# A change to a kernel

A Trainium2 kernel in Tile for eight cores. Each change is traced through the code before it is run; then its result is given, and at the end why.

## The inputs

From the reference program:

~~~python
kernel_name = 'mk_flamingo_gated_d1_seqx_r4_6d0349'
~~~

The reference program's inputs, by name, type and shape, before any split over the cores:

~~~text
x: bfloat16 [4, 512, 256]
ctx_1024: bfloat16 [4, 1024, 256]
g_xattn: bfloat16 [1]
g_ffn: bfloat16 [1]
L0_xattn_Wq: bfloat16 [256, 256]
L0_xattn_bq: bfloat16 [256]
L0_xattn_Wk: bfloat16 [256, 256]
L0_xattn_bk: bfloat16 [256]
L0_xattn_Wv: bfloat16 [256, 256]
L0_xattn_bv: bfloat16 [256]
L0_xattn_Wo: bfloat16 [256, 256]
L0_xattn_bo: bfloat16 [256]
L0_ffn_gate_w: bfloat16 [256, 8]
L0_ffn_gate_b: bfloat16 [8]
L0_ffn_sw1: bfloat16 [1, 256, 512]
L0_ffn_sb1: bfloat16 [1, 512]
L0_ffn_sw2: bfloat16 [1, 256, 256]
L0_ffn_sb2: bfloat16 [1, 256]
L0_ffn_rw1: bfloat16 [8, 256, 512]
L0_ffn_rb1: bfloat16 [8, 512]
L0_ffn_rw2: bfloat16 [8, 256, 256]
L0_ffn_rb2: bfloat16 [8, 256]
~~~

## The kernel

This version passes the check below.

~~~python
import numpy as np
import concourse.bass as bass
from concourse import mybir
from concourse.libnrt import (
    PhysicalAddress,
    get_dma_mask_from_physical,
    logical_to_physical_core_id,
)
BF = mybir.dt.bfloat16
FP = mybir.dt.float32
FR = mybir.dt.float32r
HF = mybir.dt.float16
AF = mybir.ActivationFunctionType
ALU = mybir.AluOpType
P = 128
NE = 9
def input_shard_spec():
    return {
        "x": (("core_a", "core_b"), "hbm", None),
        "ctx_1024": (("core_a", "core_b"), None, None),
    }
def kernel(tc, ins, outs):
    nc = tc.nc
    out = outs[0].rearrange("b s d -> (b s) d")
    with (
        tc.tile_pool(name="const", bufs=1) as cp,
        tc.tile_pool(name="work", bufs=2) as wp,
        tc.tile_pool(name="ptp", bufs=4) as ptp,
        tc.tile_pool(name="ps_o", bufs=1, space=bass.MemoryType.PSUM) as ps_o,
        tc.tile_pool(name="ps_w", bufs=3, space=bass.MemoryType.PSUM) as ps_w,
        tc.manual_schedule(),
    ):
        body(tc, nc, ins, out, cp, wp, ptp, ps_o, ps_w)
def body(tc, nc, ins, out, cp, wp, ptp, ps_o, ps_w):
    ps_s = None
    def bank(shape, dt=FP):
        return ps_w.tile(shape, dt, tag="w", name="w")
    def const(shape, dt, name):
        return cp.tile(shape, dt, name=name)
    row = lambda n: ins[n].rearrange("(a b) -> a b", a=1)
    half = lambda n: ins[n].rearrange("(c p) d -> p c d", p=P)
    x_sb = const([P, 2, 256], BF, "x_sb")
    wq = const([P, 2, 256], BF, "wq")
    wT = {n: const([P, 2, 256], BF, "wT_" + n) for n in ("Wk", "Wq", "Wv", "Wo")}
    ctxT = const([P, 2, 1024], BF, "ctxT")
    xs = ins["x"][0].rearrange("(h p) d -> p h d", p=P)
    ctx = ins["ctx_1024"][0]
    tload = nc.sync.dma_start_transpose
    nc.sync.dma_start(out=x_sb[:, 0, :], in_=xs[:, 0, :])
    nc.scalar.dma_start(out=wq[:], in_=half("L0_xattn_Wq"))
    tload(out=wT["Wk"][:], in_=ins["L0_xattn_Wk"][:, :])
    tload(out=ctxT[:, :, 0:256], in_=ctx[0:256, :])
    tload(out=wT["Wv"][:], in_=ins["L0_xattn_Wv"][:, :])
    tload(out=ctxT[:, :, 256:512], in_=ctx[256:512, :])
    tload(out=ctxT[:, :, 512:1024], in_=ctx[512:1024, :])
    nc.sync.dma_start(out=x_sb[:, 1, :], in_=xs[:, 1, :])
    tload(out=wT["Wo"][:], in_=ins["L0_xattn_Wo"][:, :])
    gts = const([P, 2], BF, "gts")
    nc.scalar.dma_start(out=gts[:, 0:1], in_=row("g_xattn").to_broadcast([P, 1]))
    nc.scalar.preload_act_table(AF.Exp)
    ident32 = const([P, P], FP, "ident32")
    ident = const([P, P], BF, "ident")
    identh = const([P, P], HF, "identh")
    hm8 = const([P, 8], FP, "hm8")
    hm = const([P, 4], FP, "hm")
    nc.gpsimd.memset(ident32[:], 1.0)
    nc.gpsimd.affine_select(out=ident32[:], in_=ident32[:], compare_op=ALU.is_equal, fill=0.0, base=0, pattern=[[-1, P]], channel_multiplier=1)
    idle = const([P, 512], BF, "idle")
    nc.vector.memset(idle[:], 0.0)
    brow = const([P, 4, 256], BF, "brow")
    nc.vector.memset(brow[:], 0.0)
    nc.gpsimd.dma_start(out=brow[0:1, 0, :], in_=row("L0_xattn_bq"))
    nc.gpsimd.dma_start(out=brow[0:1, 1, :], in_=row("L0_xattn_bv"))
    nc.gpsimd.memset(hm8[:], 1.0)
    nc.gpsimd.affine_select(out=hm8[:], in_=hm8[:], compare_op=ALU.is_ge, fill=0.0, base=0, pattern=[[-16, 8]], channel_multiplier=1)
    nc.gpsimd.affine_select(out=hm8[:], in_=hm8[:], compare_op=ALU.is_ge, fill=0.0, base=15, pattern=[[16, 8]], channel_multiplier=-1)
    mhalf = const([P, 1], FP, "mhalf")
    nc.vector.memset(mhalf[:], -0.5)
    ebase = const([P, 8], FP, "ebase")
    nc.vector.memset(ebase[:], float(np.e))
    nc.vector.tensor_copy(ident[:], ident32[:])
    nc.vector.tensor_copy(identh[:], ident32[:])
    V = const([P, 8, 16, 17], HF, "V")
    nc.vector.memset(V[:, :, :, 16:17], 1.0)
    b1_pad = const([P, 512], BF, "b1_pad")
    b2_pad = const([P, 256], BF, "b2_pad")
    nc.vector.memset(b1_pad[:], 0.0)
    nc.vector.memset(b2_pad[:], 0.0)
    one0 = lambda n: ident[:, 0:1].to_broadcast([P, n])
    one0h = lambda n: identh[:, 0:1].to_broadcast([P, n])
    b1r = const([P, NE, P], BF, "b1r")
    bot = const([P, 256], HF, "bot")
    cst = const([P, 256], FR, "cst")
    oneR = const([P, P], FR, "oneR")
    gatew = const([P, 2, 8], BF, "gatew")
    w1 = const([P, 2, NE, 512], BF, "w1")
    w2 = const([P, 2, NE, 256], BF, "w2")
    nc.sync.dma_start(out=brow[0:1, 2, :], in_=row("L0_xattn_bo"))
    nc.sync.dma_start(out=gts[:, 1:2], in_=row("g_ffn").to_broadcast([P, 1]))
    nc.sync.dma_start(out=brow[0:1, 3, 0:8], in_=row("L0_ffn_gate_b"))
    nc.sync.dma_start(out=gatew[:], in_=ins["L0_ffn_gate_w"].rearrange("(c p) e -> p c e", p=P))
    nc.sync.dma_start(out=b1_pad[0:8, :], in_=ins["L0_ffn_rb1"][:, :])
    nc.sync.dma_start(out=b1_pad[8:9, :], in_=ins["L0_ffn_sb1"][:, :])
    nc.sync.dma_start(out=b2_pad[0:8, :], in_=ins["L0_ffn_rb2"][:, :])
    nc.sync.dma_start(out=b2_pad[8:9, :], in_=ins["L0_ffn_sb2"][:, :])
    for c in range(2):
        nc.sync.dma_start(out=w1[:, c, 8, :], in_=ins["L0_ffn_sw1"][0][c * P:(c + 1) * P, :])
    for c in range(2):
        nc.sync.dma_start(out=w1[:, c, 0:8, :], in_=ins["L0_ffn_rw1"][:, c * P:(c + 1) * P, :].rearrange("e p f -> p e f"))
    for c in range(2):
        nc.sync.dma_start(out=w2[:, c, 8, :], in_=ins["L0_ffn_sw2"][0][c * P:(c + 1) * P, :])
        nc.sync.dma_start(out=w2[:, c, 0:8, :], in_=ins["L0_ffn_rw2"][:, c * P:(c + 1) * P, :].rearrange("e p f -> p e f"))
    def norm_a(src, safe=False):
        st = wp.tile([P, 6], FP, tag="st", name="st")
        mv = wp.tile([P, 2], FP, tag="mv", name="mv")
        ve = wp.tile([P, 1], FP, tag="ve", name="ve")
        rs = wp.tile([P, 1], FP, tag="rs", name="rs")
        nc.vector.bn_stats(st[:], src)
        nc.vector.bn_aggr(mv[:], st[:])
        nc.vector.tensor_scalar(ve[:], mv[:, 1:2], 1e-5, None, op0=ALU.add)
        if safe:
            nc.scalar.activation(rs[:], ve[:], AF.Sqrt)
            nc.vector.reciprocal(rs[:], rs[:])
        else:
            nc.gpsimd.tensor_tensor(rs[:], ve[:], mhalf[:], op=ALU.pow)
        return mv, rs
    def norm_b(src, dst, mr):
        nc.vector.tensor_scalar(dst, src, mr[0][:, 0:1], mr[1][:], op0=ALU.subtract, op1=ALU.mult)
    woR = wT["Wo"]
    KT = const([P, 2, 1024], HF, "KT")
    QX = const([P, 2, 4, P], HF, "QX")
    QX1 = const([P, 2, 8, P], HF, "QX1")
    xn = const([P, 2, 256], HF, "xn")
    xnT = const([P, 2, 2, P], HF, "xnT")
    def t_wq():
        pt = bank([P, 2, 256], BF)
        for o in range(2):
            for c in range(2):
                nc.tensor.transpose(pt[:, c, o * P:(o + 1) * P], wq[:, o, c * P:(c + 1) * P], ident[:])
        ac_copy(wT["Wq"][:], pt[:])
    Nx = {}
    def t_x(h):
        Nx[h] = norm_a(x_sb[:, h, :])
    def t_x1(h):
        norm_b(x_sb[:, h, :], xn[:, h, :], Nx[h])
    def t_x2(h):
        pt = bank([P, 2, P], HF)
        for c in range(2):
            nc.tensor.transpose(pt[:, c, :], xn[:, h, c * P:(c + 1) * P], identh[:])
        nc.vector.tensor_copy(xnT[:, h, :, :], pt[:])
    def proj_k(m, k0, k1, copy):
        n = (k1 - k0) * P
        pk = bank([P, n])
        for c in range(2):
            nc.tensor.matmul(pk[:], lhsT=wT["Wk"][:, c, m * P:(m + 1) * P], rhs=ctxT[:, c, k0 * P:k1 * P], start=c == 0, stop=c == 1)
        copy(KT[:, m, k0 * P:k1 * P], pk[:])
    Qp = {}
    def proj_q(m, hv, key=0):
        pq = Qp[m, hv, key] = bank([P, P])
        nc.tensor.matmul(pq[:], lhsT=brow[:, 0, m * P:(m + 1) * P], rhs=one0(P), start=True, stop=False)
        for c in range(2):
            nc.tensor.matmul(pq[:], lhsT=wT["Wq"][:, c, m * P:(m + 1) * P], rhs=xnT[:, hv, c, :], start=False, stop=c == 1)
    def expand_q(m, h0, h1, key=0):
        n = h1 - h0
        nc.vector.tensor_tensor(
            QX[:, m, h0:h1, :], Qp[m, 0, key][:].unsqueeze(1).to_broadcast([P, n, P]),
            hm[:, h0:h1].unsqueeze(2).to_broadcast([P, n, P]), op=ALU.mult)
    def expand_act(m, hs, key):
        for h in hs:
            nc.scalar.activation(QX[:, m, h, :], Qp[m, 0, key][:], AF.Copy, scale=hm[:, h:h + 1])
    def expand_q1(m):
        nc.vector.tensor_tensor(
            QX1[:, m, :, :], Qp[m, 1, 0][:].unsqueeze(1).to_broadcast([P, 8, P]),
            hm8[:].unsqueeze(2).to_broadcast([P, 8, P]), op=ALU.mult)
    def proj_v(kt):
        pv = bank([P, 256])
        for c in range(2):
            nc.tensor.matmul(pv[:], lhsT=ctxT[:, c, kt * P:(kt + 1) * P], rhs=wT["Wv"][:, c, :], start=c == 0, stop=c == 1)
        nc.vector.tensor_scalar(
            V[:, kt, :, 0:16], pv[:].rearrange("p (h d) -> p h d", d=16), tg[:, 0:1], None, op0=ALU.mult)
    def order(g):
        hv, r = divmod(g, 16)
        four, r = divmod(r, 8)
        m, i = divmod(r, 4)
        return hv, m, 4 * four + i
    Sb, Pb, Ob = {}, {}, {}
    def score(g):
        hv, m, kt = order(g)
        S = Sb[g] = ps_s.tile([P, 2, 4, P], FP, tag="S", name="S")
        for i in range(2):
            if 16 <= g <= 25:
                nc.tensor.matmul(S[:, i, :, :], lhsT=KT[:, m, kt * P:(kt + 1) * P], rhs=QX1[:, m, 4 * i:4 * i + 4, :], start=True, stop=True)
            else:
                r = slice(64 * i, 64 * i + 64)
                nc.tensor.matmul(S[:, i, :, :], lhsT=KT[r, m, kt * P:(kt + 1) * P], rhs=QX1[r, m, 4 * i:4 * i + 4, :] if hv else QX[r, m, :, :], start=True, stop=True, tile_position=(64 * i, 0))
    def expo(g):
        Pb[g] = ptp.tile([P, 8, P], BF, tag="pt", name="pt")
        nc.scalar.activation(Pb[g][:], Sb.pop(g)[:].rearrange("p a b q -> p (a b) q"), AF.Exp, scale=0.25)
    def pv(g):
        hv, m, kt = order(g)
        if g % 16 == 0:
            Ob[hv] = ps_o.tile([P, 16, 17], FP, tag="O", name="O")
        O, pt = Ob[hv], Pb.pop(g)
        for h in range(8):
            head = m * 8 + h
            nc.tensor.matmul(O[:, head, :], lhsT=pt[:, h, :], rhs=V[:, kt, head, :], start=g % 16 == 0 and h == 0, stop=kt == 7, skip_group_check=True)
    tg = const([P, 2], FP, "tg")
    D = [dict() for _ in range(2)]
    dv_copy = nc.vector.tensor_copy
    ac_copy = nc.scalar.copy
    b1c = const([P, 4, NE], FP, "b1c")
    bvB = const([P, 2, P], HF, "bvB")
    def bias_cols():
        pb = bank([P, 4, NE])
        for f in range(4):
            nc.tensor.matmul(pb[:, f, :], lhsT=b1_pad[:, f * P:(f + 1) * P], rhs=ident[:, 0:NE], start=True, stop=True)
        nc.vector.tensor_copy(b1c[:], pb[:])
        pv_ = bank([P, 2, P])
        for c in range(2):
            nc.tensor.matmul(pv_[:, c, :], lhsT=brow[:, 1, c * P:(c + 1) * P], rhs=one0(P), start=True, stop=True)
        nc.vector.tensor_scalar(bvB[:], pv_[:], tg[:, 0:1], None, op0=ALU.mult)
        nc.vector.tensor_scalar(bot[:], brow[:, 2, :], tg[:, 0:1], None, op0=ALU.mult)
    def out_bias():
        pc = bank([P, 256])
        nc.tensor.matmul(pc[:], lhsT=one0h(P), rhs=bot[:], start=True, stop=False)
        for c in range(2):
            nc.tensor.matmul(pc[:], lhsT=bvB[:, c, :], rhs=woR[:, c, :], start=False, stop=c == 1)
        nc.vector.tensor_copy(cst[:], pc[:])
        nc.vector.tensor_copy(oneR[:], ident32[:, 0:1].to_broadcast([P, P]))
    okt = const([P, 2, 16], BF, "okt")
    cnt = const([1, 1], mybir.dt.int32, "cnt")
    def check_a(hv):
        rc = D[hv]["rc"]
        lo = wp.tile([P, 16], BF, tag="lo", name="lo")
        hi = wp.tile([P, 16], BF, tag="hi", name="hi")
        nc.gpsimd.tensor_scalar(lo[:], rc[:], 1e-30, None, op0=ALU.is_ge)
        nc.gpsimd.tensor_scalar(hi[:], rc[:], 1e30, None, op0=ALU.is_le)
        nc.gpsimd.tensor_tensor(okt[:, hv, :], lo[:], hi[:], op=ALU.mult)
    def check_b():
        pk = bank([1, 32])
        nc.tensor.matmul(pk[:], lhsT=V[:, 0, 0, 16:17], rhs=okt[:].rearrange("p a h -> p (a h)"), start=True, stop=True)
        sm = wp.tile([1, 1], FP, tag="cn", name="cn")
        nc.vector.tensor_reduce(sm[:], pk[:], axis=mybir.AxisListType.X, op=ALU.add)
        nc.vector.tensor_copy(cnt[:], sm[:])
        nc.vector.tensor_scalar(pack[0:1, 512:513], sm[:], 4095.5, None, op0=ALU.is_lt)
    def out_a(hv):
        O = Ob[hv]
        rc = D[hv]["rc"] = wp.tile([P, 16], FP, tag="rc", name="rc")
        nc.vector.reciprocal(rc[:], O[:, :, 16])
        at = D[hv]["at"] = wp.tile([P, 16, 16], HF, tag="at", name="at")
        nc.vector.tensor_tensor(at[:], O[:, :, 0:16], rc[:].unsqueeze(2).to_broadcast([P, 16, 16]), op=ALU.mult)
    def out_b(hv, pa=None):
        pa = bank([P, 2, P], HF) if pa is None else pa
        for c in range(2):
            nc.tensor.transpose(pa[:, c, :], D[hv]["at"][:, 8 * c:8 * c + 8, :].rearrange("p h d -> p (h d)"), identh[:])
        aT = D[hv]["aT"] = wp.tile([P, 2, P], HF, tag="aT", name="aT")
        dv_copy(aT[:], pa[:])
    def out_c0(hv, po=None):
        po = D[hv]["po"] = bank([P, 256]) if po is None else po
        nc.tensor.matmul(po[:], lhsT=ident[:], rhs=x_sb[:, hv, :], start=True, stop=False)
        nc.tensor.matmul(po[:], lhsT=oneR[:], rhs=cst[:], start=False, stop=False)
    def out_c(hv):
        po = D[hv]["po"]
        for c in range(2):
            nc.tensor.matmul(po[:], lhsT=D[hv]["aT"][:, c, :], rhs=woR[:, c, :], start=False, stop=c == 1)
    def out_x(hv, copy):
        D[hv]["x1"] = wp.tile([P, 256], FP, tag="x1", name="x1")
        copy(D[hv]["x1"][:], D[hv]["po"][:])
    def out_n(hv, src="x1", safe=False):
        D[hv]["mr"] = norm_a(D[hv][src][:], safe)
    def out_c2(hv, src="x1"):
        xn2 = D[hv]["xn2"] = wp.tile([P, 256], FP, tag="xn2", name="xn2")
        norm_b(D[hv][src][:], xn2[:], D[hv]["mr"])
    def out_d(hv, names, copies, px=None):
        px = bank([P, 2, P]) if px is None else px
        for c in range(2):
            nc.tensor.transpose(px[:, c, :], D[hv]["xn2"][:, c * P:(c + 1) * P], ident32[:])
        for n, copy in zip(names, copies):
            D[hv][n] = wp.tile([P, 2, P], FR if n == "xR" else HF, tag=n, name=n)
            copy(D[hv][n][:], px[:])
    def gate_a(hv, safe=False, between=(), more=(), pre=None):
        xR = D[hv]["xR"]
        lg = bank([P, 8])
        nc.tensor.matmul(lg[:], lhsT=one0(P), rhs=brow[:, 3, 0:8], start=True, stop=False)
        for c in range(2):
            for f in between[2 * c:2 * c + 2]:
                f()
            nc.tensor.matmul(lg[:], lhsT=xR[:, c, :], rhs=gateR[:, c, :], start=False, stop=c == 1)
        if pre:
            pre()
        more = list(more)
        other = lambda: more.pop(0)() if more else None
        m8 = wp.tile([P, 8], FP, tag="m8", name="m8")
        nc.vector.max(m8[:], lg[:])
        other()
        ld = wp.tile([P, 8], FP, tag="ld", name="ld")
        nc.vector.tensor_scalar(ld[:], lg[:], m8[:, 0:1], None, op0=ALU.subtract)
        ex = wp.tile([P, 8], FP, tag="ex", name="ex")
        if safe:
            nc.scalar.activation(ex[:], ld[:], AF.Exp)
        elif hv:
            nc.scalar.activation(ex[:], ld[:], AF.Tanh, scale=0.5)
        else:
            nc.gpsimd.tensor_tensor(ex[:], ebase[:], ld[:], op=ALU.pow)
        mk = wp.tile([P, 8], FP, tag="mk", name="mk")
        ix = wp.tile([P, 8], mybir.dt.uint32, tag="ix", name="ix")
        nc.vector.max_index(ix[:], m8[:], lg[:])
        other()
        fx = wp.tile([P, 2], FP, tag="fx", name="fx")
        nc.vector.tensor_copy(fx[:], ix[:, 0:2])
        other()
        nc.vector.tensor_scalar(mk[:], iota8[:], fx[:, 0:1], None, op0=ALU.is_equal)
        other()
        nc.vector.scalar_tensor_tensor(mk[:], iota8[:], fx[:, 1:2], mk[:], op0=ALU.is_equal, op1=ALU.add)
        D[hv].update(ex=ex, mk=mk)
    def gate_b(hv, safe=False, more=()):
        ex, mk = D[hv]["ex"], D[hv]["mk"]
        more = list(more)
        other = lambda: more.pop(0)() if more else None
        if hv and not safe:
            de = wp.tile([P, 8], FP, tag="de", name="de")
            nc.vector.tensor_scalar(de[:], ex[:], -1.0, 1.0, op0=ALU.mult, op1=ALU.add)
            other()
            nc.vector.reciprocal(de[:], de[:])
            other()
            nc.vector.scalar_tensor_tensor(ex[:], ex[:], 1.0, de[:], op0=ALU.add, op1=ALU.mult)
            other()
        sm = wp.tile([P, 1], FP, tag="sm", name="sm")
        nc.vector.tensor_reduce(sm[:], ex[:], axis=mybir.AxisListType.X, op=ALU.add)
        other()
        rm = wp.tile([P, 1], FP, tag="rm", name="rm")
        nc.vector.reciprocal(rm[:], sm[:])
        other()
        cw = cws[hv]
        nc.vector.scalar_tensor_tensor(cw[:, 0:8], ex[:], rm[:], mk[:], op0=ALU.mult, op1=ALU.mult)
    def gate_c(hv, q):
        cw = cws[hv]
        if q == 0:
            D[hv]["cwB"] = wp.tile([P, 8, P], BF, tag="cwB", name="cwB")
        pb = bank([P, 4, P])
        for e in range(4):
            nc.tensor.matmul(pb[:, e, :], lhsT=cw[:, 4 * q + e:4 * q + e + 1].to_broadcast([P, P]), rhs=ident[:], start=True, stop=True)
        (ac_copy if hv else dv_copy)(D[hv]["cwB"][:, 4 * q:4 * q + 4, :], pb[:])
    def gate_d(hv):
        pw = bank([NE, P], BF)
        nc.tensor.transpose(pw[:], cws[hv][:], ident[:])
        nc.vector.tensor_copy(cwT[hv][0:NE, :], pw[:])
    cws = [const([P, NE], BF, "cw%d" % i) for i in range(2)]
    cwT = [const([P, P], BF, "cwT%d" % i) for i in range(2)]
    H = [const([P, NE, 2, P], BF, "H%d" % i) for i in range(2)]
    yo0 = const([P, 256], BF, "yo0")
    AB = {}
    def up_part(e, hv, lo, hi, bias):
        ab, x = AB[e, hv], D[hv]["xT"]
        if bias:
            nc.tensor.matmul(ab[:, lo:hi, :], lhsT=b1r[:, e, :], rhs=ident[:, lo:hi].unsqueeze(2).to_broadcast([P, hi - lo, P]), start=True, stop=False, skip_group_check=True)
        for f in range(lo, hi):
            for c in range(2):
                nc.tensor.matmul(ab[:, f, :], lhsT=w1[:, c, e, f * P:(f + 1) * P], rhs=x[:, c, :], start=not bias and c == 0, stop=c == 1, skip_group_check=True)
    def chunks(e, hv, ab):
        AB[e, hv] = ab
        return [lambda f=f: up_part(e, hv, f, f + 1, False) for f in range(4)]
    def up_a(e, hv, ab=None, bias=True):
        AB[e, hv] = bank([P, 4, P]) if ab is None else ab
        up_part(e, hv, 0, 2, bias)
    def up_b(e, hv, bias=False):
        up_part(e, hv, 2, 4, bias)
    def up(e, hv, ab=None):
        AB[e, hv] = bank([P, 4, P]) if ab is None else ab
        up_part(e, hv, 0, 4, True)
    def act_0(e, hv):
        sg = D[hv]["sg", e] = wp.tile([P, 2, P], BF, tag="sg", name="sg")
        th = wp.tile([P, 2, P], BF, tag="th", name="th")
        nc.scalar.activation(th[:], AB[e, hv][:, 0:2, :], AF.Tanh, scale=0.5)
        nc.gpsimd.tensor_scalar(sg[:], th[:], 0.5, 0.5, op0=ALU.mult, op1=ALU.add)
    def act_1(e, hv):
        if e < 8:
            sg = D[hv]["sg", e]
            cb = D[hv]["cwB"][:, e:e + 1, :].to_broadcast([P, 2, P])
            nc.vector.tensor_tensor(sg[:], sg[:], cb, op=ALU.mult)
    def act_2(e, hv):
        ss = D[hv]["ss", e] = wp.tile([P, 2, P], BF, tag="ss", name="ss")
        nc.vector.tensor_tensor(ss[:], AB[e, hv][:, 0:2, :], D[hv]["sg", e][:], op=ALU.mult)
    def act_3(e, hv):
        value(e, hv, D[hv]["ss", e], False)
    def value(e, hv, by, biased):
        ab = AB.pop((e, hv))
        if biased:
            nc.vector.tensor_tensor(H[hv][:, e], ab[:, 2:4, :], by[:], op=ALU.mult)
        else:
            for f in range(2):
                nc.vector.scalar_tensor_tensor(H[hv][:, e, f, :], ab[:, 2 + f, :], b1c[:, 2 + f, e:e + 1], by[:, f, :], op0=ALU.add, op1=ALU.mult)
    def act_s(e, hv, n=2):
        ab = AB[e, hv]
        sg = D[hv]["sg", e] = wp.tile([P, 2, P], BF, tag="sgs", name="sg", bufs=4)
        if n == 0:
            nc.scalar.activation(sg[:], ab[:, 0:2, :], AF.Silu)
        for f in range(n):
            nc.scalar.activation(sg[:, f, :], ab[:, f, :], AF.Silu, bias=b1c[:, f, e:e + 1])
    def act_v(e, hv):
        sb = D[hv]["sb", e] = wp.tile([P, 2, P], BF, tag="sbs", name="sb", bufs=4)
        ac_copy(sb[:], AB.pop((e, hv))[:, 2:4, :])
    def act_hv(e, hv):
        nc.vector.tensor_tensor(H[hv][:, e], D[hv]["sb", e][:], D[hv]["sg", e][:], op=ALU.mult)
    def act_h(e, hv, biased=True):
        value(e, hv, D[hv]["sg", e], biased)
    def act_w(e, hv, eng=None):
        cb = D[hv]["cwB"][:, e:e + 1, :].to_broadcast([P, 2, P])
        (eng or nc.vector).tensor_tensor(H[hv][:, e], H[hv][:, e], cb, op=ALU.mult)
    def down(hv, es, last=False):
        y = D[hv]["y"]
        for e in es:
            for f in range(2):
                nc.tensor.matmul(y[:], lhsT=H[hv][:, e, f, :], rhs=w2[:, f, e, :], start=False, stop=last and e == es[-1] and f == 1)
    def down_start(hv):
        y = D[hv]["y"] = ps_o.tile([P, 256], FP, tag="O", name="y") if hv == 0 else bank([P, 256])
        nc.tensor.matmul(y[:], lhsT=cwT[hv][:], rhs=b2_pad[:], start=True, stop=False)
    def finish(hv, dst=None):
        dst = pack[:, 256 * hv:256 * hv + 256] if dst is None else dst
        nc.vector.scalar_tensor_tensor(dst, D[hv]["y"][:], tg[:, 1:2], D[hv]["x1"][:], op0=ALU.mult, op1=ALU.add)
    ps_cm = tc.tile_pool(name="ps_s", bufs=2, space=bass.MemoryType.PSUM)
    ps_s = ps_cm.__enter__()
    junk = ps_o.tile([P, 512], FP, tag="O", name="junk")
    for _ in range(5):
        nc.tensor.matmul(junk[:], lhsT=idle[:, 0:P], rhs=idle[:], start=True, stop=True)
    def keep_warm(n, k=1, t=None):
        t = bank([P, n]) if t is None else t
        for _ in range(k):
            nc.tensor.matmul(t[:, 0:n], lhsT=idle[:, 0:P], rhs=idle[:, 0:n], start=True, stop=True)
    t_x(0)
    nc.gpsimd.tensor_tensor(hm[:], hm8[:, 0:4], hm8[:, 4:8], op=ALU.add)
    t_wq()
    for _ in range(2):
        nc.tensor.matmul(junk[:], lhsT=idle[:, 0:P], rhs=idle[:], start=True, stop=True)
    t_x1(0)
    t_x2(0)
    proj_k(0, 0, 2, ac_copy)
    proj_q(0, 0)
    proj_q(0, 0, 1)
    expand_q(0, 0, 3)
    expand_act(0, (3,), 1)
    nc.scalar.activation(tg[:, 0:1], gts[:, 0:1], AF.Tanh)
    score(0)
    score(1)
    proj_k(0, 2, 4, dv_copy)
    proj_q(1, 0)
    proj_k(1, 0, 2, dv_copy)
    expand_q(1, 0, 4)
    gateR = const([P, 2, 8], FR, "gateR")
    iota8 = const([P, 8], FP, "iota8")
    for i in range(8):
        nc.gpsimd.memset(iota8[:, i:i + 1], float(i))
    nc.gpsimd.memset(b1r[:], 0.0)
    nc.sync.dma_start(out=b1r[0:4, 0:8, :], in_=ins["L0_ffn_rb1"].rearrange("e (f p) -> f e p", p=P))
    nc.sync.dma_start(out=b1r[0:4, 8, :], in_=ins["L0_ffn_sb1"][0].rearrange("(f p) -> f p", p=P))
    recv = [const([P, 8, 256], BF, "recv0"), const([P, 8, 514], BF, "recv1")]
    pack = const([P, 514], BF, "pack")
    nc.gpsimd.memset(recv[0][:], 0.0)
    nc.gpsimd.memset(pack[:, 512:514], 0.0)
    for hv in range(2):
        nc.gpsimd.memset(cwT[hv][:], 0.0)
        nc.gpsimd.memset(cws[hv][:, 8:9], 1.0)
    fill = {g: [] for g in range(33)}
    add = lambda g, f, *a, **k: fill[g].append(lambda: f(*a, **k))
    add(0, proj_v, 0)
    add(1, proj_v, 1)
    add(2, proj_k, 1, 2, 4, dv_copy)
    add(2, proj_v, 2)
    add(2, t_x, 1)
    add(4, nc.gpsimd.memset, recv[1][:], 0.0)
    add(3, proj_v, 3)
    add(4, proj_k, 0, 4, 6, dv_copy)
    add(4, t_x1, 1)
    add(5, proj_v, 4)
    add(6, proj_k, 0, 6, 8, dv_copy)
    add(6, t_x2, 1)
    add(7, proj_v, 5)
    add(8, proj_k, 1, 4, 6, dv_copy)
    add(9, proj_v, 6)
    add(10, proj_k, 1, 6, 8, dv_copy)
    add(11, proj_v, 7)
    add(11, proj_q, 0, 1)
    add(11, expand_q1, 0)
    add(12, proj_q, 1, 1)
    add(13, expand_q1, 1)
    add(11, lambda: nc.scalar.activation(tg[:, 1:2], gts[:, 1:2], AF.Tanh))
    add(14, bias_cols)
    add(15, out_bias)
    add(14, dv_copy, gateR[:], gatew[:])
    for g in range(12, 15):
        add(g, keep_warm, 256)
    add(16, out_a, 0)
    add(16, check_a, 0)
    add(17, out_c0, 0)
    add(17, out_b, 0)
    add(18, out_c, 0)
    add(18, out_x, 0, dv_copy)
    add(18, out_n, 0)
    add(20, out_c2, 0)
    add(21, out_d, 0, ("xR", "xT"), (dv_copy, dv_copy))
    add(22, gate_a, 0)
    add(23, up_a, 8, 0)
    add(24, up_b, 8, 0)
    add(24, gate_b, 0)
    add(25, act_0, 8, 0)
    add(25, up_a, 0, 0)
    add(25, up_b, 0, 0)
    add(25, act_2, 8, 0)
    add(25, act_3, 8, 0)
    add(25, gate_c, 0, 0)
    add(27, act_0, 0, 0)
    add(27, up_a, 1, 0, None, False)
    add(27, up_b, 1, 0, True)
    for f in (act_1, act_2, act_3):
        add(27, f, 0, 0)
    add(29, gate_c, 0, 1)
    add(29, gate_d, 0)
    late = {g: [] for g in range(32)}
    for g in range(31):
        late[g + 2 if g < 10 else 18 if g == 16 else g + 1].append(g)
    pair0 = 25
    for g in range(32):
        expo(g)
        if g < pair0:
            if g + 2 < min(32, pair0 + 1):
                score(g + 2)
            for k in late[g]:
                pv(k)
            for f in fill[g]:
                f()
        elif g % 2 and g < 31:
            score(g + 1)
            score(g + 2)
            for k in late[g] + [g]:
                pv(k)
            for f in fill[g - 1] * (g > pair0) + fill[g]:
                f()
    nc.scalar.preload_act_table(AF.Silu)
    ps_cm.__exit__(None, None, None)
    with tc.tile_pool(name="ps_t", bufs=4, space=bass.MemoryType.PSUM, reuse_waits="tile") as ps_t:
        def up_0(e):
            up_a(e, 0, ps_t.tile([P, 4, P], FP, tag="t", name="t"), False)
            up_b(e, 0, True)
        def up_1(e, ab=None):
            up_a(e, 1, ps_t.tile([P, 4, P], FP, tag="t", name="t") if ab is None else ab, False)
            up_b(e, 1)
            act_s(e, 1)
        def act_sv(e):
            act_s(e, 0)
            act_v(e, 0)
        def act_hw(e, eng=None):
            act_hv(e, 0)
            act_w(e, 0, eng)
        pv(30)
        up_0(2)
        pv(31)
        out_a(1)
        up_0(3)
        out_b(1, ps_t.tile([P, 2, P], HF, tag="t", name="pa"))
        act_sv(1)
        act_sv(2)
        out_c0(1, ps_t.tile([P, 256], FP, tag="t", name="po"))
        up_a(4, 0, bank([P, 4, P]), False)
        out_c(1)
        out_n(1, "po")
        up_b(4, 0, True)
        check_a(1)
        act_sv(3)
        out_x(1, ac_copy)
        act_sv(4)
        up_0(5)
        act_hw(1)
        act_hw(2, nc.gpsimd)
        out_c2(1, "po")
        up_0(6)
        act_sv(5)
        down_start(0)
        down(0, [8, 0])
        out_d(1, ("xT", "xR"), (dv_copy, ac_copy))
        down(0, [1])
        up_0(7)
        def pre():
            act_sv(6)
            act_s(0, 1)
        gate_a(1, between=chunks(0, 1, ps_t.tile([P, 4, P], FP, tag="t", name="t")), pre=pre,
               more=[lambda: act_hv(3, 0), lambda: act_hv(4, 0), lambda: act_w(3, 0), lambda: act_w(4, 0)])
        gate_b(1, more=[lambda: act_hv(5, 0), lambda: act_w(5, 0, nc.gpsimd), lambda: act_hv(6, 0), lambda: act_w(6, 0)])
        up_1(1)
        act_sv(7)
        up_1(2, bank([P, 4, P]))
        up_1(3, bank([P, 4, P]))
        act_h(0, 1, False)
        act_h(1, 1, False)
        up_a(4, 1, ps_t.tile([P, 4, P], FP, tag="t", name="t"), False)
        up_b(4, 1)
        gate_c(1, 0)
        act_s(4, 1)
        act_h(2, 1, False)
        down(0, [2, 3, 4])
        gate_c(1, 1)
        act_hw(7)
        act_h(3, 1, False)
        act_w(0, 1, nc.gpsimd)
        gate_d(1)
        act_w(1, 1)
        act_h(4, 1, False)
        down(0, [5, 6, 7], True)
        finish(0, yo0[:])
        up_1(5)
        act_w(2, 1, nc.gpsimd)
        check_b()
        up_1(6)
        act_h(5, 1, False)
        act_w(3, 1)
        down_start(1)
        up_1(7)
        act_w(4, 1, nc.gpsimd)
        act_h(6, 1, False)
        down(1, [0, 1, 2])
        act_w(5, 1)
        up_1(8)
        act_h(7, 1, False)
        act_w(6, 1, nc.gpsimd)
        act_w(7, 1)
        act_h(8, 1, False)
        down(1, [3, 4, 5, 7, 6, 8], True)
        ac_copy(pack[:, 0:256], yo0[:])
        inside = nc.values_load(cnt[0:1, 0:1], engines=[mybir.EngineType.PE, mybir.EngineType.Activation, mybir.EngineType.DVE], min_val=0, max_val=4096)
        finish(1)
        def again(hv):
            O = Ob[hv] = ps_o.tile([P, 16, 17], FP, tag="O", name="O")
            for head in range(16):
                m, b, h = head // 8, head // 4 % 2, head % 4
                r = slice(0, P) if hv else slice(64 * b, 64 * b + 64)
                q = QX1[:, m, head % 8, :] if hv else QX[r, m, h, :]
                mx = wp.tile([P, 2], FP, tag="mx", name="mx")
                S = []
                for i in range(2):
                    S.append(ps_t.tile([P, 512], FP, tag="t", name="S"))
                    nc.tensor.matmul(S[i][:], lhsT=q, rhs=KT[r, m, i * 512:(i + 1) * 512], start=True, stop=True, tile_position=(0 if hv else 64 * b, 0))
                    nc.vector.tensor_reduce(mx[:, i:i + 1], S[i][:], axis=mybir.AxisListType.X, op=ALU.max)
                nm = wp.tile([P, 1], FP, tag="nm", name="nm")
                nc.vector.tensor_scalar(nm[:], mx[:, 0:1], mx[:, 1:2], -0.25, op0=ALU.max, op1=ALU.mult)
                pq = wp.tile([P, 8, P], BF, tag="pq", name="pq")
                for i in range(2):
                    nc.scalar.activation(pq[:, 4 * i:4 * i + 4, :].rearrange("p k n -> p (k n)"), S[i][:], AF.Exp, bias=nm[:], scale=0.25)
                pp = bank([P, 8, P], BF)
                for k in range(8):
                    nc.tensor.transpose(pp[:, k, :], pq[:, k, :], ident[:])
                pT = wp.tile([P, 8, P], BF, tag="pT", name="pT")
                nc.vector.tensor_copy(pT[:], pp[:])
                for k in range(8):
                    nc.tensor.matmul(O[:, head, :], lhsT=pT[:, k, :], rhs=V[:, k, head, :], start=head == 0 and k == 0, stop=k == 7, skip_group_check=True)
            out_a(hv)
            out_b(hv)
            out_c0(hv)
            out_c(hv)
            out_x(hv, dv_copy)
            out_n(hv, safe=True)
            out_c2(hv)
            out_d(hv, ("xR", "xT"), (dv_copy, dv_copy))
            gate_a(hv, True)
            gate_b(hv, True)
            gate_c(hv, 0)
            gate_c(hv, 1)
            gate_d(hv)
            y = D[hv]["y"] = ps_o.tile([P, 256], FP, tag="O", name="y")
            nc.tensor.matmul(y[:], lhsT=cwT[hv][:], rhs=b2_pad[:], start=True, stop=False)
            for e in (8, 0, 1, 2, 3, 4, 5, 6, 7):
                up(e, hv)
                act_s(e, hv, 0)
                act_h(e, hv)
                if e < 8:
                    act_w(e, hv)
                down(hv, [e], e == 7)
            finish(hv)
        with tc.If(inside < 4096, preferred_fallthrough_block=False):
            for hv in range(2):
                again(hv)
    groups = [list(range(8))]
    with tc.collective(replica_groups=groups, shared_outs=[recv[0][:], recv[1][:]], sems=2) as cc:
        for arm in tc.SwitchCoreId([mybir.EngineType.Pool]):
            rank = arm.logical % 8
            base = arm.logical - rank
            root = logical_to_physical_core_id(base, arm.node_id_4)
            pa = PhysicalAddress.from_phys(root, node_id=arm.node_id_4)
            if not rank:
                cc.wait_entry_barrier(synchronizes=[recv[0][:], recv[1][:]])
            for i, src in enumerate((yo0, pack)):
                if rank:
                    cc.remote_dma(
                        recv[i][:, rank, :], src[:],
                        remote_sem=cc.sems[i], pid=pa.pnc, routing_id=pa.rid,
                        dma_engine_mask=get_dma_mask_from_physical(int(arm) % 128, root))
                else:
                    total = sum(
                        bin(get_dma_mask_from_physical(logical_to_physical_core_id(base + r, arm.node_id_4), root)).count("1")
                        for r in range(1, 8))
                    cc.wait_inc(cc.sems[i], total, acquire=[recv[i][:]])
    ov = out.rearrange("(r h p) d -> h p r d", r=8, h=2)
    nc.sync.dma_start(out=ov[0][:, 1:8, :], in_=recv[0][:, 1:8, :])
    for hv in range(2):
        nc.scalar.dma_start(out=ov[hv][:, 0, :], in_=pack[:, 256 * hv:256 * hv + 256])
    nc.sync.dma_start(out=ov[1][:, 1:8, :], in_=recv[1][:, 1:8, 256:512])
    redo = const([1, 1], mybir.dt.int32, "redo")
    rsum = const([1, 1], FP, "rsum")
    nc.vector.tensor_reduce(rsum[:], recv[1][0:1, 1:8, 512], axis=mybir.AxisListType.X, op=ALU.add)
    nc.vector.tensor_copy(redo[:], rsum[:])
    again0 = nc.values_load(redo[0:1, 0:1], engines=[mybir.EngineType.SP], min_val=0, max_val=7)
    with tc.If(again0 > 0):
        nc.sync.dma_start(out=ov[0][:, 1:8, :], in_=recv[1][:, 1:8, 0:256])
~~~

## The check

Each version is built for the chip and then run in the instruction-level simulator with its race detector on. The run must end, and the outputs must be finite and agree with the reference within bounds. A version can fail by a data race, a semaphore race, a deadlock, NaN or inf, wrong values, a read of memory that it has not written, or a refusal by the build. The simulator fills memory that was never written with NaN and refuses most reads of bytes that still belong to an earlier tile. Tile gives a tile its slot at its first write; tiles of one tag take their slots in the order in which the code first writes them, while other ready work may be reordered; a deadlock over slots is found when the kernel is built. The race detector takes semaphore waits and drains, with what follows from them, as order. Queue order serves between TensorE's matmuls and transposes, except in the row-tile case below; on another engine it does not order a compute instruction's write after an earlier compute instruction's read, whatever the distance. It also counts as data races, when nothing orders them, two engines on one PSUM bank and 32-partition quadrant, reads included; two matmuls from different row tiles of one tiling mode into one bank and quadrant; and two Pool instructions in which different Q7 cores both read or both write the same 16 partitions, the cores being counted from each operand's start partition. A wait on an engine's compute instruction covers its earlier compute instructions. Most reads of SBUF or PSUM bytes last written under another tensor's name are refused, padding included.

## Change 1, to the kernel above

~~~diff
--- before.py
+++ after.py
@@ -307,11 +307,18 @@
         nc.vector.max_index(ix[:], m8[:], lg[:])
         other()
         fx = wp.tile([P, 2], FP, tag="fx", name="fx")
-        nc.vector.tensor_copy(fx[:], ix[:, 0:2])
-        other()
-        nc.vector.tensor_scalar(mk[:], iota8[:], fx[:, 0:1], None, op0=ALU.is_equal)
-        other()
-        nc.vector.scalar_tensor_tensor(mk[:], iota8[:], fx[:, 1:2], mk[:], op0=ALU.is_equal, op1=ALU.add)
+        if hv and not safe:
+            mj = wp.tile([P, 8], FP, tag="mj", name="mj")
+            nc.gpsimd.tensor_copy(fx[:], ix[:, 0:2])
+            nc.gpsimd.tensor_scalar(mk[:], iota8[:], fx[:, 0:1], None, op0=ALU.is_equal)
+            nc.gpsimd.tensor_scalar(mj[:], iota8[:], fx[:, 1:2], None, op0=ALU.is_equal)
+            nc.gpsimd.tensor_tensor(mk[:], mk[:], mj[:], op=ALU.add)
+        else:
+            nc.vector.tensor_copy(fx[:], ix[:, 0:2])
+            nc.vector.tensor_scalar(mk[:], iota8[:], fx[:, 0:1], None, op0=ALU.is_equal)
+            nc.vector.scalar_tensor_tensor(mk[:], iota8[:], fx[:, 1:2], mk[:], op0=ALU.is_equal, op1=ALU.add)
+        while more:
+            other()
         D[hv].update(ex=ex, mk=mk)
     def gate_b(hv, safe=False, more=()):
         ex, mk = D[hv]["ex"], D[hv]["mk"]
@@ -359,7 +366,7 @@
                 nc.tensor.matmul(ab[:, f, :], lhsT=w1[:, c, e, f * P:(f + 1) * P], rhs=x[:, c, :], start=not bias and c == 0, stop=c == 1, skip_group_check=True)
     def chunks(e, hv, ab):
         AB[e, hv] = ab
-        return [lambda f=f: up_part(e, hv, f, f + 1, False) for f in range(4)]
+        return [lambda: up_part(e, hv, 0, 1, False), lambda: up_part(e, hv, 1, 2, False), lambda: up_part(e, hv, 2, 4, True)]
     def up_a(e, hv, ab=None, bias=True):
         AB[e, hv] = bank([P, 4, P]) if ab is None else ab
         up_part(e, hv, 0, 2, bias)
@@ -541,9 +548,9 @@
         def up_0(e):
             up_a(e, 0, ps_t.tile([P, 4, P], FP, tag="t", name="t"), False)
             up_b(e, 0, True)
-        def up_1(e, ab=None):
+        def up_1(e, ab=None, biased=False):
             up_a(e, 1, ps_t.tile([P, 4, P], FP, tag="t", name="t") if ab is None else ab, False)
-            up_b(e, 1)
+            up_b(e, 1, biased)
             act_s(e, 1)
         def act_sv(e):
             act_s(e, 0)
@@ -583,27 +590,27 @@
             act_sv(6)
             act_s(0, 1)
         gate_a(1, between=chunks(0, 1, ps_t.tile([P, 4, P], FP, tag="t", name="t")), pre=pre,
-               more=[lambda: act_hv(3, 0), lambda: act_hv(4, 0), lambda: act_w(3, 0), lambda: act_w(4, 0)])
-        gate_b(1, more=[lambda: act_hv(5, 0), lambda: act_w(5, 0, nc.gpsimd), lambda: act_hv(6, 0), lambda: act_w(6, 0)])
-        up_1(1)
+               more=[lambda: act_hv(3, 0), lambda: act_hv(4, 0), lambda: act_hv(5, 0)])
+        for e in (3, 4, 5):
+            act_w(e, 0, nc.gpsimd)
+        gate_b(1, more=[lambda: act_h(0, 1), lambda: act_hv(6, 0), lambda: act_w(6, 0)])
+        up_1(1, None, True)
         act_sv(7)
-        up_1(2, bank([P, 4, P]))
-        up_1(3, bank([P, 4, P]))
-        act_h(0, 1, False)
-        act_h(1, 1, False)
-        up_a(4, 1, ps_t.tile([P, 4, P], FP, tag="t", name="t"), False)
-        up_b(4, 1)
+        up_1(2, bank([P, 4, P]), True)
+        act_h(1, 1)
+        up_1(3, bank([P, 4, P]), True)
+        act_h(2, 1)
+        up_1(4, None, True)
         gate_c(1, 0)
-        act_s(4, 1)
-        act_h(2, 1, False)
+        act_h(3, 1)
+        act_hv(7, 0)
+        act_w(7, 0, nc.gpsimd)
         down(0, [2, 3, 4])
         gate_c(1, 1)
-        act_hw(7)
-        act_h(3, 1, False)
+        act_h(4, 1)
+        gate_d(1)
         act_w(0, 1, nc.gpsimd)
-        gate_d(1)
         act_w(1, 1)
-        act_h(4, 1, False)
         down(0, [5, 6, 7], True)
         finish(0, yo0[:])
         up_1(5)
~~~

### Trace

1. The diff, hunk by hunk.
- `gate_a` tail: for `hv and not safe`, `fx`, `mk` and a new `mj` (tag "mj", [P, 8] fp32, 2 slots) are computed on Pool. Otherwise VectorE does it as before, without the interleaved `other()`. A `while more: other()` drains the list.
- `chunks`: four pieces become three: f=0, f=1, and 2..4 with bias. It touches the PSUM tile of expert 0, half 1.
- `up_1`: new `biased` passed to `up_b`.
- Tail: `act_w` 3, 4, 5 and 7 of half 0 move to Pool; `act_h` of experts 0 to 4, half 1, becomes biased and moves earlier; `up_1(4, None, True)` replaces the split expert 4; `gate_d(1)` moves above `act_w(0, 1, ...)`. Tags touched: "sgs" (4), "sbs" (4), "t" (4 banks), "w" (3 banks).

2. List accounting. `gate_a(1)` gets three callbacks. `other()` runs after `nc.vector.max` (act_hv 3) and after `max_index` (act_hv 4), and the loop pops the last (act_hv 5). `gate_b` has three slots in its `hv and not safe` branch: after `de`, after its reciprocal, and after the `ex` update. They take `act_h(0, 1)`, `act_hv(6, 0)`, `act_w(6, 0)`. The calls `gate_a(0)` and `gate_a(hv, True)` have empty lists, so the loop ends at once. `between[2:4]` of a three-element list yields one element, so all three chunks are issued. Nothing is lost.

3. Is each bias added exactly once? For expert 0, `up_part(e, hv, 2, 4, True)` puts `b1r[:, e, :]` times `ident[:, 2:4]` into columns 2 and 3, and `act_h(0, 1)` now has `biased=True`, which multiplies without `b1c`. Experts 1 to 4 pass `True` to `up_1` and use `act_h(e, 1)`. Experts 5 to 8 keep `up_1(e)` and `act_h(e, 1, False)`. Gate columns 0 and 1 still receive `b1c` in `act_s`. All nine agree.

4. Accumulation flags in that bank. f=0 runs with start at c=0 and finishes; f=1 does likewise. The bias matmul, start=True, covers columns 256..511 of the bank and clears the bits of the whole 2 KiB bank. The Trainium skill says that only bits are cleared, not data, so the finished f=0 and f=1 values stay. The f=2 and f=3 matmuls have `start=not bias and c == 0` = False and add onto the bias. The open `lg` group lies in another bank ("w" against "t"), so the interleaving does not clear its bits. The sums are right.

5. Are `b1r` and the unbiased rows ready? `b1r` is zeroed by Pool, and its rows 0..3 are loaded by two DMAs before the main loop; half 0 already reads it through `up_b(e, 0, True)`. Rows 4..127 are zero, and column f of `ident` makes the contraction pick row f only. Closed.

6. The new Pool work. `nc.gpsimd.tensor_copy(fx[:], ix[:, 0:2])` reads uint32 in SBUF, written by `max_index`; indices 0..7 are exact in fp32. Two `tensor_scalar` compares take `fx` columns as [P, 1] fp32 operands and `iota8`; then `mk + mj`. No operand is in PSUM. The result is the same sum of two equality masks. Every operand starts at partition 0, so each Q7 core meets its own 16 partitions in all four. `mk` is read by VectorE only in the last line of `gate_b`, and the dependency through the tile gives that read a wait. The Trainium skill does not list a pointer scalar for Pool's `tensor_scalar` specifically; nothing printed forbids it.

7. Could the "sgs" slots lock? First writes in order: (1,0), (2,0), (3,0), (4,0), (5,0), (6,0), (0,1), (1,1), (7,0), (2,1), (3,1), (4,1), (5,1), (6,1), (7,1), (8,1). Write 7, in `pre`, needs (3,0) released by act_hv 3, which is later in the code but on VectorE, after `max`. `max` needs only `lg` from PE, and PE's inputs there are the `xR` and `xT` copies issued earlier. Write 8 needs act_hv 4; write 9 act_hv 5, now in `gate_a`; write 10 `act_h(0, 1)`; write 11 act_hv 6; both in `gate_b`. `gate_b` starts on `ex`, whose Tanh is in ScalarE's queue behind write 7 only. `act_h(0, 1)` needs write 7, also done. No cycle so far.

8. The rest of that ring. Write 12, in `up_1(4)`, needs `act_h(1, 1)`, issued on VectorE after `cw`. `cw` waits for `mk` on Pool, whose inputs are `ix` and `iota8`; Pool's own earlier work waits only on earlier products. Write 13 needs `act_h(2, 1)`, write 14 `act_h(3, 1)`, write 15 `act_hv(7, 0)`, write 16 `act_h(4, 1)`, each issued before its claimant. "sbs" write 7 (`act_v(7, 0)`) needs (3,0), freed by act_hv 3. The ring advances.

9. PSUM tag "t". In order: experts 2, 3, `pa`, `po`, 5, 6, 7, (0,1), (1,1), (4,1), (5,1), (6,1), (7,1), (8,1). (0,1) needs `po`, last read by `out_c2(1, "po")` and `out_x`. (1,1) needs AB(5,0), read by `act_sv(5)`; (4,1) needs AB(6,0), read by `act_sv(6)`; (5,1) and (6,1) need AB(7,0), by `act_sv(7)`, and (0,1), by `act_h(0, 1)`, in whichever order these are released; (7,1) `act_h(1, 1)`; (8,1) `act_h(4, 1)`. All readers precede in code.

10. PSUM tag "w", three slots: AB(4,0), `px`, `lg`, (2,1), (3,1), gate_c q0, q1, `gate_d`, check_b, y. q0 needs `lg`, last read by `max_index`. q1 needs (2,1), released by `act_h(2, 1)`, before `gate_c(1, 0)`. `gate_d` needs (3,1), released by `act_h(3, 1)`, ahead of `gate_c(1, 1)`. PE at q1 therefore waits on VectorE work whose Silu is already issued.

11. Does ScalarE's changed order block? `act_s(4, 1)` now precedes the q0 `ac_copy`. It needs AB(4,1) from PE, issued before q0's matmuls, and `act_h(1, 1)`, which does not need `cwB` of half 1. PE's `down(0, [2, 3, 4])` needs Pool's scaling of 3 and 4, which needs act_hv 3 and 4 and `cwB` of half 0. None waits on a later ScalarE item.

12. Weighting of H. Half 0: 3, 4, 5, 7 on Pool, 6 on VectorE, each once, after its `act_hv` and before `down(0, ...)`. Half 1: `act_w(0)` and `act_w(1)` follow both `gate_c` halves and their `act_h`; 2 to 7 are unchanged. Moving `gate_d(1)` changes only queue position; `cwT[1]` is read later, in `down_start(1)`. `mj` adds 32 bytes per slot before padding, a negligible growth.

13. Weighing. No value is lost or doubled, each slot claim has a releaser that can run, and cross-engine reads follow tracked tiles. The riskiest new access is VectorE's read of Pool's `mk` in the `cw` line, closed by the tile dependency on `nc.gpsimd.tensor_tensor(mk[:], mk[:], mj[:], op=ALU.add)`. A residual doubt is Pool's pointer-scalar compare being refused. The forecast is a pass.

Verdict before the run: it passes the check (chance of passing: 83 in 100).

### Result

The version passed the check.

## Why change 1 passed

A near version read memory that it had not written, or went out of bounds:

~~~text
concourse.bass_interp.WorkerFailure: Worker process crashed during simulation: 1 (exit code 1), 2 (exit code 1), 3 (exit code 1), 4 (exit code 1), 5 (exit code 1), 6 (exit code 1), 7 (exit code 1), 8 (exit code 1)
Worker 1 raised RuntimeError: Attempt to read data for sbuf tensor H0_195 (id: 47) accessed memory that's uninitialized
(The other workers' errors are in this exception's `raised`, and on stderr.)
~~~

From that version to this one:

~~~diff
--- before.py
+++ after.py
@@ -318,4 +318,6 @@
             nc.vector.tensor_scalar(mk[:], iota8[:], fx[:, 0:1], None, op0=ALU.is_equal)
             nc.vector.scalar_tensor_tensor(mk[:], iota8[:], fx[:, 1:2], mk[:], op0=ALU.is_equal, op1=ALU.add)
+        while more:
+            other()
         D[hv].update(ex=ex, mk=mk)
     def gate_b(hv, safe=False, more=()):
~~~

The place most likely to break is the callback list of `gate_a(1)`. It holds three items, `act_hv(3, 0)`, `act_hv(4, 0)` and `act_hv(5, 0)`, but before its closing loop the rewritten body calls `other()` only twice: after `nc.vector.max` and after `nc.vector.max_index`. `other` pops one item per call, and nothing but that loop consumes the rest of the list in `gate_a`.

`while more: other()` pops the third item, so `act_hv(5, 0)` writes `H[0][:, 5]`. Only then does `for e in (3, 4, 5): act_w(e, 0, nc.gpsimd)` read and rewrite it.

The near version lacks just those two lines. There the third lambda was dropped silently, and the Pool `act_w(5, 0, nc.gpsimd)` read a part of H0 that no instruction had written. The message names `H0_195` as uninitialized; it gives no index, but expert 5 is the only part of H0 that the missing lines leave without a writer. The deciding rule, that a version can fail by a read of memory that it has not written, comes from the check, and the count of pops comes from the code.

The kernel before the change had more `other()` calls in `gate_a`: four for a list of four, so nothing was left over.

The trace in hindsight. The forecast was right. Step 2 decided it: three callbacks, two `other()` calls, and the loop that "pops the last (act_hv 5)", which is the very line the near version lacked. Step 12 adds that each `act_w` follows its `act_hv`.

Step 7 is false in "behind write 7 only": `pre` issues `act_sv(6)` before `act_s(0, 1)`, so the sixth write, its `act_v` copy and earlier ScalarE work also stand ahead of the Tanh. No cycle follows, since the sixth write needs only `act_hv(2, 0)`, issued earlier. Step 1 is false in saying that `act_w` 5 of half 0 moves to Pool: the kernel before the change already had `act_w(5, 0, nc.gpsimd)`, so only 3, 4 and 7 change engine.

The pass settles the doubt of steps 6 and 13: the build accepts Pool's `tensor_scalar` compare with a [P, 1] operand. A chip was not run.

To carry over. When calls that drain a callback list are removed or the list is resized, count the pops against the items on each branch, and check that every buffer a dropped item would write has another writer before its first read.
